# A change to a kernel

A Trainium2 kernel in Tile for eight cores. Each change is traced through the code before it is run; then its result is given, and at the end why.

## The inputs

From the reference program:

~~~python
kernel_name = 'mk_conv_seq_d2_conv_nchw512_3912d8'
~~~

The reference program's inputs, by name, type and shape, before any split over the cores:

~~~text
x: bfloat16 [8, 512, 32, 32]
L0_conv_Wq: bfloat16 [512, 512]
L0_conv_bq: bfloat16 [512]
L0_conv_Wk: bfloat16 [512, 512]
L0_conv_bk: bfloat16 [512]
L0_conv_Wv: bfloat16 [512, 512]
L0_conv_bv: bfloat16 [512]
L0_conv_Wo: bfloat16 [512, 512]
L0_conv_bo: bfloat16 [512]
L0_conv_Wsp: bfloat16 [8, 512]
L0_conv_bsp: bfloat16 [8]
L0_conv_Wse1: bfloat16 [32, 512]
L0_conv_bse1: bfloat16 [32]
L0_conv_Wse2: bfloat16 [512, 32]
L0_conv_bse2: bfloat16 [512]
L0_conv_gamma: bfloat16 [512]
L0_conv_beta: bfloat16 [512]
L1_conv_PE: bfloat16 [32, 32, 32]
L1_conv_Wq: bfloat16 [256, 512]
L1_conv_bq: bfloat16 [256]
L1_conv_Wk: bfloat16 [256, 512]
L1_conv_bk: bfloat16 [256]
L1_conv_Wv: bfloat16 [512, 512]
L1_conv_bv: bfloat16 [512]
L1_conv_W1: bfloat16 [512, 512]
L1_conv_b1: bfloat16 [512]
L1_conv_W2: bfloat16 [512, 512]
L1_conv_b2: bfloat16 [512]
~~~

## The kernel

This version passes the check below.

~~~python
import math
from contextlib import ExitStack
import ml_dtypes
import numpy as np
from concourse import bass, mybir
from concourse.libnrt import PhysicalAddress, get_dma_mask_from_physical, logical_to_physical_core_id
BF = mybir.dt.bfloat16
F32 = mybir.dt.float32
AF = mybir.ActivationFunctionType
OP = mybir.AluOpType
AX = mybir.AxisListType
NT = 8
CT = 4
H = 8
def input_shard_spec():
    return {"x": (("core_a", "core_b", "hbm"), None, None, None)}
def _pool_tables():
    n = np.arange(1024)
    r, c = n // 32, n % 32
    pm = np.zeros((1024, 49), np.float32)
    up = np.zeros((49, 1024), np.float32)
    for i in range(7):
        r0, r1 = math.floor(i * 32 / 7), math.ceil((i + 1) * 32 / 7)
        for j in range(7):
            c0, c1 = math.floor(j * 32 / 7), math.ceil((j + 1) * 32 / 7)
            pm[(r >= r0) & (r < r1) & (c >= c0) & (c < c1), i * 7 + j] = 1.0
    cell = (r * 7 // 32) * 7 + (c * 7 // 32)
    up[cell, n] = 1.0
    return pm, up
SCALE0 = 0.125
SCALE1 = 1.0 / math.sqrt(32.0)
def send_piece(tc, cc, sem, dst_ap, src_ap, first, stores):
    for arm in tc.SwitchCoreId([mybir.EngineType.Pool, mybir.EngineType.SP], n=256):
        rank = arm.logical % 8
        if rank == 0:
            if first:
                cc.wait_entry_barrier(synchronizes=dst_ap(None))
            inc = 0
            for r in range(1, 8):
                src = logical_to_physical_core_id(arm.logical + r, arm.node_id_4, trn_type="TRN2")
                inc += bin(get_dma_mask_from_physical(src, arm.pa.phys)).count("1")
            cc.wait_inc(sem, inc, acquire=dst_ap(None))
            stores()
        else:
            dst = logical_to_physical_core_id(arm.logical - rank, arm.node_id_4, trn_type="TRN2")
            pa = PhysicalAddress.from_phys(dst, node_id=arm.node_id_4)
            cc.remote_dma(dst_ap(rank), src_ap, remote_sem=sem, pid=pa.pnc, routing_id=pa.rid,
                          dma_engine_mask=get_dma_mask_from_physical(arm.pa.phys, dst))
def kernel(tc, ins, outs):
    nc = tc.nc
    out = outs[0]
    pm_np, up_np = _pool_tables()
    pm_d = nc.inline_tensor(np.ascontiguousarray(pm_np.reshape(8, 128, 49).transpose(1, 0, 2)), name="pm_tab")
    up_d = nc.inline_tensor(up_np.astype(ml_dtypes.bfloat16), name="up_tab")
    id_d = nc.inline_tensor(np.eye(128).astype(ml_dtypes.bfloat16), name="id_tab")
    hm_np = np.zeros((128, 2), np.float32)
    for i in range(2):
        hm_np[(np.arange(128) % 64) // 32 == i, i] = 1.0
    hmask_d = nc.inline_tensor(hm_np, name="hmask_tab")
    def mm(*a, **k):
        return tc.keep_in_program_order(nc.tensor.matmul(*a, **k))
    def pin(inst, on=True):
        return tc.keep_in_program_order(inst) if on else inst
    def trn(*a):
        return tc.keep_in_program_order(nc.tensor.transpose(*a))
    with ExitStack() as es:
        cp = es.enter_context(tc.sbuf_pool(name="const", bufs=1))
        ep = es.enter_context(tc.sbuf_pool(name="epool", bufs=14))
        sp = es.enter_context(tc.sbuf_pool(name="small", bufs=2))
        ps_av = es.enter_context(tc.psum_pool(name="ps_av", bufs=1))
        ps0 = ExitStack()
        ps_s = ps0.enter_context(tc.psum_pool(name="ps_s0", bufs=2))
        ps_pj = ps0.enter_context(tc.psum_pool(name="ps_pj", bufs=2))
        def slot(dt=F32):
            return ps_s.tile([128, 2, 512] if dt == F32 else [128, 4, 512], dt, tag="s", name="s")
        bsrc = ["pj"]
        flip = [0]
        def bank(dt=F32):
            shape = [128, 1, 512] if dt == F32 else [128, 2, 512]
            if bsrc[0] == "pj":
                return ps_pj.tile(shape, dt, tag="pj", name="pj")
            if bsrc[0] == "av":
                flip[0] ^= 1
                return ps_av.tile(shape, dt, tag=f"av{flip[0]}", name="pj")
            return slot(dt)
        def accs():
            return [ps_av.tile([128, 512], F32, tag=f"av{j}", name=f"av{j}") for j in range(2)]
        xs = cp.tile([128, CT, 1024], BF, name="xs", tag="tx")
        xin = ins["x"].rearrange("b (t p) h w -> p (b t) (h w)", p=128)
        for t in range(CT):
            (nc.sync if t % 2 == 0 else nc.scalar).dma_start(out=xs[:, t, :], in_=xin[:, t, :])
        wse1 = cp.tile([32, 512], BF, name="wse1")
        nc.sync.dma_start(out=wse1[:], in_=ins["L0_conv_Wse1"][:, :])
        ident = cp.tile([128, 128], BF, name="ident")
        nc.scalar.dma_start(out=ident[:], in_=id_d[:, :])
        wse2 = cp.tile([128, CT, 32], BF, name="wse2")
        nc.scalar.dma_start(out=wse2[:], in_=ins["L0_conv_Wse2"].rearrange("(t p) j -> p t j", p=128))
        wT = {}
        for nm in ["L0_conv_Wq", "L0_conv_Wk", "L0_conv_Wv", "L0_conv_Wo", "L1_conv_Wq", "L1_conv_Wk",
                   "L1_conv_Wv", "L1_conv_W1", "L1_conv_W2"]:
            ro = ins[nm].shape[0]
            w = cp.tile([128, CT, ro], BF, name="wT_" + nm, tag="tw_" + nm)
            nc.sync.dma_start_transpose(out=w[:, :, :], in_=ins[nm][:, :])
            wT[nm] = w
        col = {}
        vcols = {}
        def load_vecs(tag, vecs):
            n = sum(k for _, k in vecs)
            vrow = cp.tile([n, 128], BF, name="vrow" + tag)
            o = 0
            for name, k in vecs:
                if k == 2:
                    for c in range(2):
                        for d in range(2):
                            nc.gpsimd.dma_start(out=vrow[o:o + 2, d * 64 + c * 32:d * 64 + c * 32 + 32],
                                                in_=ins[name].rearrange("(k c d e) -> c d k e", k=2, c=2, d=2)[c, d])
                else:
                    nc.gpsimd.dma_start(out=vrow[o:o + k, :], in_=ins[name].rearrange("(k p) -> k p", p=128))
                col[name] = (tag, o)
                o += k
            return vrow
        def turn_vecs(tag, vrow):
            n = vrow.shape[0]
            p = bank(BF)
            trn(p[:, 0, 0:n], vrow[:, :], ident[0:n, 0:n])
            vcols[tag] = cp.tile([128, n], F32, name="vcol" + tag)
            nc.vector.tensor_copy(vcols[tag][:], p[:, 0, 0:n])
        def vc(name, t, k=1):
            tag, o = col[name]
            return vcols[tag][:, o + t:o + t + k]
        def vcd(name, t):
            tag, o = col[name]
            return vcols[tag][:, bass.ds(t + o, 1)]
        vrow_a = load_vecs("a", [("L0_conv_bse2", 4), ("L0_conv_bq", 4), ("L0_conv_bk", 4)])
        bse1 = cp.tile([32, 1], BF, name="bse1")
        nc.gpsimd.dma_start(out=bse1[:], in_=ins["L0_conv_bse1"].rearrange("(p f) -> p f", f=1))
        wsp = cp.tile([8, 512], BF, name="wsp")
        nc.gpsimd.dma_start(out=wsp[:], in_=ins["L0_conv_Wsp"][:, :])
        rows = cp.tile([1, 512 * 2 + 8], BF, name="rows")
        nc.gpsimd.dma_start(out=rows[:, 1024:1032], in_=ins["L0_conv_bsp"].rearrange("(o f) -> o f", o=1))
        pm = cp.tile([128, NT, 49], F32, name="pm", tag="toT")
        nc.gpsimd.dma_start(out=pm[:], in_=pm_d[:, :, :])
        up = cp.tile([49, 1024], BF, name="up")
        nc.gpsimd.dma_start(out=up[:], in_=up_d[:, :])
        vrow_b = load_vecs("b", [("L0_conv_bv", 4), ("L0_conv_gamma", 4), ("L0_conv_beta", 4), ("L1_conv_b1", 4),
                                 ("L1_conv_b2", 4), ("L1_conv_bq", 2), ("L1_conv_bk", 2)])
        for i, nm in enumerate(["L0_conv_bo", "L1_conv_bv"]):
            nc.gpsimd.dma_start(out=rows[:, 512 * i:512 * (i + 1)], in_=ins[nm].rearrange("(o f) -> o f", o=1))
        hmask = cp.tile([128, 2], F32, name="hmask")
        nc.gpsimd.dma_start(out=hmask[:], in_=hmask_d[:, :])
        k1 = cp.tile([128, 2, 1024], BF, name="k1")
        def load_pe():
            for t in range(2):
                for j in range(4):
                    nc.gpsimd.dma_start(out=k1[32 * j:32 * j + 32, t, :], in_=ins["L1_conv_PE"].rearrange("d h w -> d (h w)"))
        load_pe()
        ones = cp.tile([1, 128], BF, name="ones")
        nc.vector.memset(ones[:], 1.0)
        onesc = cp.tile([128, 1], F32, name="onesc")
        nc.vector.memset(onesc[:], 1.0)
        e8 = cp.tile([1, 128], BF, name="e8")
        nc.vector.memset(e8[:], 0.0)
        nc.vector.memset(e8[:, 8:9], 1.0)
        xpow = cp.tile([128, 1], F32, name="xpow")
        nc.vector.memset(xpow[:], -0.5)
        mrow = cp.tile([128, 1024], BF, name="mrow")
        mv = cp.tile([128, CT, 128], BF, name="mv")
        psum_x = cp.tile([128, CT], F32, name="psum_x")
        xf = cp.tile([128, CT, 1024], BF, name="xf", tag="txf")
        for t in range(CT):
            nc.vector.tensor_scalar(xf[:, t, :], xs[:, t, :], 1.0, 0.0, OP.mult, OP.add, accum_out=psum_x[:, t:t + 1])
        w_ps = slot(BF)
        for t in range(CT):
            trn(w_ps[:, 0, t * 32:(t + 1) * 32], wse1[:, t * 128:(t + 1) * 128], ident[0:32, 0:32])
        for t in range(CT):
            trn(w_ps[0:32, 2, t * 128:(t + 1) * 128], wse2[:, t, :], ident[:, :])
        wse1T = cp.tile([128, CT, 32], BF, name="wse1T")
        nc.scalar.copy(wse1T[:], w_ps[:, 0, 0:128].rearrange("p (t k) -> p t k", t=CT))
        wse2T = cp.tile([32, 512], BF, name="wse2T")
        nc.scalar.copy(wse2T[:], w_ps[0:32, 2, :])
        turn_vecs("a", vrow_a)
        w3_ps = slot(BF)
        for t in range(CT):
            trn(w3_ps[:, 0, t * 8:t * 8 + 8], wsp[:, t * 128:(t + 1) * 128], ident[0:8, 0:8])
        wspT = cp.tile([128, CT, 8], BF, name="wspT")
        nc.scalar.copy(wspT[:], w3_ps[:, 0, 0:32].rearrange("p (t k) -> p t k", t=CT))
        pooled = cp.tile([128, CT], BF, name="pooled")
        nc.vector.tensor_scalar(pooled[:], psum_x[:], 1.0 / 1024, None, OP.mult)
        h_ps = slot()
        for t in range(CT):
            mm(h_ps[0:32, 0, 0:1], wse1T[:, t, :], pooled[:, t:t + 1], start=t == 0, stop=t == CT - 1)
        h1 = cp.tile([32, 1], BF, name="h1")
        nc.vector.tensor_scalar(h1[:], h_ps[0:32, 0, 0:1], bse1[:], 0.0, OP.add, OP.max)
        for t in range(CT):
            mm(h_ps[:, 1, t:t + 1], wse2T[:, t * 128:(t + 1) * 128], h1[:], start=True, stop=True)
        cw = cp.tile([128, CT], F32, name="cw")
        nc.vector.tensor_tensor(cw[:], h_ps[:, 1, 0:CT], vc("L0_conv_bse2", 0, 4), OP.add)
        nc.scalar.activation(cw[:], cw[:], AF.Tanh, scale=0.5)
        nc.vector.tensor_scalar(cw[:], cw[:], 0.5, 0.5, OP.mult, OP.add)
        for t in (0, 3, 1, 2):
            if t == 3:
                nc.scalar.activation(xf[:, t, :], xs[:, t, :], AF.Copy, scale=cw[:, t:t + 1])
            else:
                nc.vector.tensor_scalar(xf[:, t, :], xs[:, t, :], cw[:, t:t + 1], None, OP.mult)
        sp_ps = slot()
        for n in range(NT):
            for t in range(CT):
                mm(sp_ps[:, 0, n * 8:n * 8 + 8], xs[:, t, n * 128:(n + 1) * 128], wspT[:, t, :],
                   start=(n == 0 and t == 0), stop=False, skip_group_check=True)
        for n in range(NT):
            mm(sp_ps[:, 0, n * 8:n * 8 + 8], ones[:, 0:128], rows[:, 1024:1032], start=False, stop=True, skip_group_check=True)
        th = cp.tile([128, 64], F32, name="th")
        nc.scalar.activation(th[:], sp_ps[:, 0, 0:64], AF.Tanh, scale=0.5)
        mgb = cp.tile([49, 8], BF, name="mgb")
        mtok = cp.tile([128, NT, H], F32, name="mtok")
        minv = cp.tile([128, NT, H], F32, name="minv")
        def mask_cells():
            p = bank()
            for n in range(NT):
                mm(p[0:49, 0, 0:8], pm[:, n, :], th[:, n * 8:n * 8 + 8], start=n == 0, stop=n == NT - 1)
            nc.vector.tensor_scalar(mgb[:], p[0:49, 0, 0:8], 0.0, None, OP.is_gt)
        def mask_tokens():
            p = bank()
            for n in range(NT):
                mm(p[:, 0, n * 8:n * 8 + 8], up[:, n * 128:(n + 1) * 128], mgb[:], start=True, stop=True)
            nc.vector.tensor_copy(mtok[:], p[:, 0, 0:64].rearrange("p (n h) -> p n h", n=NT))
            nc.vector.tensor_copy(v0[:, :, :, 64:65], mtok[:].unsqueeze(3))
            nc.vector.tensor_scalar(minv[:], mtok[:], -1.0, 1.0, OP.mult, OP.add)
        def mask_rows():
            nc.vector.memset(mrow[:], 1.0)
            for c in range(2):
                p = bank()
                mm(p[0:8, 0, :], mgb[:], up[:, c * 512:(c + 1) * 512], start=True, stop=True)
                nc.vector.tensor_scalar(mrow[0:8, c * 512:(c + 1) * 512], p[0:8, 0, :], -1.0, 1.0, OP.mult, OP.add)
        qk0 = cp.tile([128, 2, CT, 1024], BF, name="qk0", tag="tqk0")
        q0, k0 = qk0[:, 0], qk0[:, 1]
        v01 = cp.tile([128, NT * H * 65 + NT * 512], BF, name="v01", tag="tv01")
        v0 = v01[:, 0:NT * H * 65].rearrange("p (m h d) -> p m h d", m=NT, h=H)
        v1 = v01[:, NT * H * 65:].rearrange("p (m c) -> p m c", m=NT)
        est = cp.tile([128, 16, 2, 512], BF, name="est", tag="tbig")
        X1 = cp.tile([128, CT, 1024], BF, name="X1")
        qz = cp.tile([128, 2, 2, 1024], BF, name="qz")
        oT = cp.tile([128, CT, 1024], BF, name="oT", tag="toT")
        u9 = cp.tile([128, 512], BF, name="u9")
        bvb = cp.tile([128, 512], BF, name="bvb")
        wqk1 = {}
        dens = cp.tile([128, 128], F32, name="dens")
        denall = dens[:, 0:64].rearrange("p (a t j n) -> p a t j n", a=2, t=CT, j=2)
        tot0 = dens[:, 64:96].rearrange("p (h m j) -> p h m j", h=CT, m=4)
        sum1 = dens[:, 96:128].rearrange("p (h m j) -> p h m j", h=CT, m=4)
        sum0 = cp.tile([128, CT, 4, 2, 2], F32, name="sum0")
        def hsl(a):
            return slice(a * 512, (a + 1) * 512)
        def proj0(p, b, dst, w, bn, t, c, act=False):
            for ct in range(CT):
                mm(p[:, b, :], wT[w][:, ct, t * 128:(t + 1) * 128], xf[:, ct, hsl(c)], start=ct == 0, stop=ct == CT - 1)
            yield
            if act:
                nc.scalar.activation(dst[:, t, hsl(c)], p[:, b, :], AF.Identity, bias=vc(bn, t))
            else:
                nc.vector.tensor_scalar(dst[:, t, hsl(c)], p[:, b, :], vc(bn, t), None, OP.add)
        def q_0(p, b, t, c, act=False):
            return proj0(p, b, q0, "L0_conv_Wq", "L0_conv_bq", t, c, act)
        def k_0(p, b, t, c, act=False):
            return proj0(p, b, k0, "L0_conv_Wk", "L0_conv_bk", t, c, act)
        def v_0(p, b, m):
            for ct in range(CT):
                mm(p[:, b, :], xf[:, ct, m * 128:(m + 1) * 128], wT["L0_conv_Wv"][:, ct, :], start=ct == 0, stop=ct == CT - 1)
            yield
            mb = mtok[:, m, :].unsqueeze(2).to_broadcast([128, H, 64])
            nc.vector.tensor_tensor(v0[:, m, :, 0:64], p[:, b, :].rearrange("p (h d) -> p h d", h=H), mb, OP.mult)
            vdone.add(m)
        vdone = set()
        def mean_rows(p, b):
            xmean = cp.tile([128, CT], BF, name="xmean")
            nc.vector.tensor_tensor(xmean[:], pooled[:], cw[:], OP.mult)
            for t in range(CT):
                for ct in range(CT):
                    mm(p[:, b, t:t + 1], wT["L0_conv_Wv"][:, ct, t * 128:(t + 1) * 128], xmean[:, ct:ct + 1],
                       start=ct == 0, stop=ct == CT - 1)
            yield
            nc.vector.memset(mv[:], 0.0)
            for t in range(CT):
                for j in range(2):
                    nc.vector.tensor_copy(mv[64 * j:64 * j + 64, t, 2 * t + j:2 * t + j + 1], p[64 * j:64 * j + 64, b, t:t + 1])
                nc.vector.tensor_copy(mv[:, t, 8:9], vc("L0_conv_bv", t))
        def u_rows(p, b):
            for ct in range(CT):
                mm(p[:, b, :], mv[:, ct, :], wT["L0_conv_Wo"][:, ct, :], start=ct == 0, stop=False)
            mm(p[:, b, :], e8[:], rows[:, 0:512], start=False, stop=True)
            yield
            nc.vector.tensor_copy(u9[:], p[:, b, :])
        def bv_rows(p, b):
            mm(p[:, b, :], ones[:, 0:128], rows[:, 512:1024], start=True, stop=True)
            yield
            nc.vector.tensor_copy(bvb[:], p[:, b, :])
        def prep_l1():
            for nm in ("L1_conv_Wq", "L1_conv_Wk"):
                w = cp.tile([128, CT, 256], BF, name="wp_" + nm)
                src = wT[nm][:].rearrange("p t (k c d e) -> p t k c d e", k=2, c=2, d=2)
                dst = w[:].rearrange("p t (k d c e) -> p t k d c e", k=2, c=2, d=2)
                for t in range(CT):
                    for k in range(2):
                        for c in range(2):
                            nc.gpsimd.tensor_copy(dst[:, t, k, :, c, :], src[:, t, k, c, :, :])
                wqk1[nm] = w
            start_qk()
        def start_qk():
            for t in range(2):
                for i in range(2):
                    nc.vector.tensor_scalar(qz[:, t, i, :], k1[:, t, :], vc("L1_conv_bq", t), hmask[:, i:i + 1], OP.add, OP.mult)
                nc.vector.tensor_scalar(k1[:, t, :], k1[:, t, :], vc("L1_conv_bk", t), None, OP.add)
        at = {}
        atT = {}
        yn = {}
        def half_tiles(a):
            at[a] = cp.tile([128, 4, 512], BF, name=f"at{a}", tag="tat")
            atT[a] = cp.tile([128, CT, 512], BF, name=f"atT{a}", tag=f"tatT{a}")
            yn[a] = cp.tile([128, 4, 512], BF, name=f"yn{a}", tag="tyn")
        def s_0(u):
            a, t, m = u
            s = slot()
            ms = slice(m * 128, (m + 1) * 128)
            for j in range(2):
                mm(s[:, j, :], k0[64 * j:64 * j + 64, t, ms], q0[64 * j:64 * j + 64, t, hsl(a)], start=True, stop=True)
            e = ep.tile([128, 2, 512], BF, tag="e", name="e")
            nc.scalar.activation(e[:], s[:], AF.Exp, scale=SCALE0)
            return e
        def av_0(a, t, m, e, av):
            for n in range(4):
                for j in range(2):
                    mm(av[j][:, n * 65:n * 65 + 65], e[:, j, n * 128:(n + 1) * 128], v0[:, m, 2 * t + j, :],
                       start=(m == 0 and n == 0), stop=m == NT - 1, skip_group_check=True)
        def fin_0(a, t, av):
            den = denall[:, a, t]
            mi = minv[:, 4 * a:4 * a + 4, 2 * t:2 * t + 2].rearrange("p n h -> p h n")
            mk = mtok[:, 4 * a:4 * a + 4, 2 * t:2 * t + 2].rearrange("p n h -> p h n")
            avv = [av[j][:, 0:260].rearrange("p (n d) -> p n d", n=4) for j in range(2)]
            r = sp.tile([128, 2, 4], F32, tag="r", name="r")
            for j in range(2):
                nc.vector.tensor_tensor(den[:, j], avv[j][:, :, 64], mi[:, j], OP.add)
            nc.vector.reciprocal(r[:], den)
            nc.vector.tensor_tensor(r[:], r[:], mk, OP.mult)
            for j in range(2):
                h = 2 * t + j
                nc.vector.tensor_tensor(at[a][:, :, h * 64:(h + 1) * 64], avv[j][:, :, 0:64],
                                        r[:, j].unsqueeze(2).to_broadcast([128, 4, 64]), OP.mult)
        def tr_at(p, b, a, t):
            for n in range(4):
                trn(p[:, b, n * 128:(n + 1) * 128], at[a][:, n, t * 128:(t + 1) * 128], ident[:])
            yield
            pin(nc.vector.tensor_copy(atT[a][:, t, :], p[:, b, :]), a == 1)
        def wo_ln(p, b, a, n):
            ns = slice((4 * a + n) * 128, (4 * a + n + 1) * 128)
            y = p[:, b, :]
            mm(y, mrow[:, ns], u9[:], start=True, stop=False, skip_group_check=True)
            for ct in range(CT):
                mm(y[:, ct * 128:(ct + 1) * 128], xf[:, ct, ns], ident[:], start=False, stop=False, skip_group_check=True)
            for ct in range(CT):
                if ct == CT - 1 and a == 1:
                    yield
                mm(y, atT[a][:, ct, n * 128:(n + 1) * 128], wT["L0_conv_Wo"][:, ct, :], start=False, stop=ct == CT - 1, skip_group_check=True)
            yield
            yield from norm(y, yn[a][:, n, :], a == 1)
        def norm(y, dst, on=False):
            st = sp.tile([128, 6], F32, tag="st", name="st")
            pin(nc.vector.bn_stats(st[:], y), on)
            mvv = sp.tile([128, 2], F32, tag="mvv", name="mvv")
            pin(nc.vector.bn_aggr(mvv[:], st[:]), on)
            rs = sp.tile([128, 1], F32, tag="rs", name="rs")
            pin(nc.vector.tensor_scalar(rs[:], mvv[:, 1:2], 1e-5, None, OP.add), on)
            nc.gpsimd.tensor_tensor(rs[:], rs[:], xpow[:], OP.pow)
            yield
            pin(nc.vector.tensor_scalar(dst, y, mvv[:, 0:1], rs[:], OP.subtract, OP.mult), on)
        def tr_x1(p, b, a, ct):
            for n in range(4):
                trn(p[:, b, n * 128:(n + 1) * 128], yn[a][:, n, ct * 128:(ct + 1) * 128], ident[:])
            yield
            pin(nc.vector.tensor_scalar(X1[:, ct, hsl(a)], p[:, b, :], vc("L0_conv_gamma", ct), vc("L0_conv_beta", ct), OP.mult, OP.add), a == 1)
        def proj1(p, b, nm, t, c):
            for ct in range(CT):
                mm(p[:, b, :], wqk1[nm][:, ct, t * 128:(t + 1) * 128], X1[:, ct, hsl(c)], start=ct == 0, stop=ct == CT - 1)
        def q_1(p, b, t, c):
            proj1(p, b, "L1_conv_Wq", t, c)
            yield
            for i in range(2):
                qd = qz[:, t, i, hsl(c)]
                nc.vector.scalar_tensor_tensor(qd, p[:, b, :], hmask[:, i:i + 1], qd, OP.mult, OP.add)
        def k_1(p, b, t, c):
            proj1(p, b, "L1_conv_Wk", t, c)
            yield
            nc.vector.tensor_tensor(k1[:, t, hsl(c)], p[:, b, :], k1[:, t, hsl(c)], OP.add)
        def v_1(p, b, m):
            for ct in range(CT):
                mm(p[:, b, :], X1[:, ct, m * 128:(m + 1) * 128], wT["L1_conv_Wv"][:, ct, :], start=ct == 0, stop=ct == CT - 1)
            yield
            pin(nc.vector.tensor_tensor(v1[:, m, :], p[:, b, :], bvb[:], OP.add), m < 4)
        def s_1pair(hp, m, c, e):
            t, i = divmod(hp, 2)
            s = slot()
            ms = slice(m * 128, (m + 1) * 128)
            for j in range(2):
                mm(s[:, j, :], k1[64 * j:64 * j + 64, t, ms], qz[64 * j:64 * j + 64, t, i, hsl(c)], start=True, stop=True)
            nc.scalar.activation(e, s[:], AF.Exp, scale=SCALE1)
        def sums(hp, m, e, part):
            for j in range(2):
                jk = sp.tile([128, 512], BF, tag="jk", name="jk")
                nc.vector.tensor_scalar(jk[:], e[:, j, :], 1.0, 0.0, OP.mult, OP.add, accum_out=sum0[:, hp, m, j, part:part + 1])
        def s_1full(hp, m):
            t, i = divmod(hp, 2)
            ms = slice(m * 128, (m + 1) * 128)
            s = [slot(), slot()]
            for c in range(2):
                for j in range(2):
                    mm(s[j][:, c, :], k1[64 * j:64 * j + 64, t, ms], qz[64 * j:64 * j + 64, t, i, hsl(c)], start=True, stop=True)
            es_ = []
            for j in range(2):
                e = ep.tile([128, 2, 512], BF, tag="e", name="e")
                nc.scalar.activation(e[:], s[j][:], AF.Exp, scale=SCALE1, accum_out=sum1[:, hp, m - 4, j:j + 1])
                es_.append(e)
            return es_
        vn = {}
        def vscale0(hp):
            sm = sp.tile([128, 4, 2], F32, tag="sm", name="sm")
            nc.vector.tensor_tensor(tot0[:, hp], sum0[:, hp, :, :, 0], sum0[:, hp, :, :, 1], OP.add)
            nc.vector.reciprocal(sm[:], tot0[:, hp])
            w = cp.tile([128, 8, 2, 64], BF, tag="tw_L1_conv_W" + "qk"[hp % 2], name="vn")
            nc.vector.tensor_tensor(w[:, 0:4], v1[:, 0:4, hp * 128:(hp + 1) * 128].rearrange("p m (h d) -> p m h d", h=2),
                                    sm[:].unsqueeze(3).to_broadcast([128, 4, 2, 64]), OP.mult)
            vn[hp] = w
        def vscale1(hp, m):
            sm = sp.tile([128, 2], F32, tag="sm1", name="sm1")
            nc.vector.reciprocal(sm[:], sum1[:, hp, m - 4, :])
            nc.vector.tensor_tensor(vn[hp][:, m], v1[:, m, hp * 128:(hp + 1) * 128].rearrange("p (h d) -> p h d", h=2),
                                    sm[:].unsqueeze(2).to_broadcast([128, 2, 64]), OP.mult)
        def av_1(hp, m, ea, eb, av):
            for c in range(2):
                for j, e in enumerate((ea[c], eb[c])):
                    mm(av[c][64 * j:64 * j + 64, :], vn[hp][:, m, j, :], e, start=m == 0, stop=m == NT - 1)
        def fin_1(hp, c, av, act):
            (nc.scalar.copy if act else nc.vector.tensor_copy)(oT[:, hp, hsl(c)], av[c][:])
        def chunk(*work, dt=F32):
            if bsrc[0] != "s" and (dt == F32 or len(work) > 2):
                per = 1 if dt == F32 else 2
                for i in range(0, len(work), per):
                    p = bank(dt)
                    parts = [f(p, b, *args) for b, (f, *args) in enumerate(work[i:i + per])]
                    for g in parts:
                        next(g)
                    for g in parts:
                        for _ in g:
                            pass
                return
            p = bank(dt)
            parts = [f(p, b, *args) for b, (f, *args) in enumerate(work)]
            for g in parts:
                next(g)
            for g in parts:
                for _ in g:
                    pass
        half_tiles(0)
        L0U = [(a, t, m) for a in range(2) for t in range(CT) for m in range(NT)]
        held = {}
        def begin(key, *w, dt=F32):
            def run():
                p = bank(dt)
                held[key] = [f(p, b, *args) for b, (f, *args) in enumerate(w)]
                for g in held[key]:
                    next(g)
            return run
        def step(*keys):
            def run():
                for k in keys:
                    for g in held[k]:
                        next(g, None)
            return run
        def src(to):
            return lambda: bsrc.__setitem__(0, to)
        def work(*w, dt=F32):
            return lambda: chunk(*w, dt=dt)
        bg = {
            0: [work((v_0, 0), (v_0, 1))],
            1: [work((k_0, 1, 0), (k_0, 1, 1))],
            2: [work((q_0, 1, 0), (v_0, 2))],
            3: [work((v_0, 3), (v_0, 4))],
            4: [work((v_0, 5),)],
            5: [work((v_0, 6), (k_0, 2, 0))],
            6: [work((v_0, 7), (k_0, 2, 1))],
            7: [work((q_0, 2, 0),)],
            8: [work((k_0, 3, 0),), lambda: turn_vecs("b", vrow_b)],
            9: [work((k_0, 3, 1),), prep_l1],
            10: [work((q_0, 3, 0),)],
            12: [mask_rows, work((tr_at, 0, 0), (tr_at, 0, 1), dt=BF)],
            13: [work((q_0, 0, 1),)],
            14: [work((mean_rows,),), work((bv_rows,),)],
            15: [work((u_rows,),)],
            16: [lambda: half_tiles(1), work((q_0, 1, 1),)],
            17: [work((tr_at, 0, 2), (tr_at, 0, 3), dt=BF)],
            18: [work((wo_ln, 0, 0),)],
            19: [work((wo_ln, 0, 1),)],
            20: [work((wo_ln, 0, 2),)],
            21: [work((wo_ln, 0, 3),)],
            22: [work((q_0, 2, 1),)],
            23: [work(*[(tr_x1, 0, ct) for ct in range(CT)], dt=BF)],
            24: [work((k_1, 0, 0),)],
            25: [work((q_1, 0, 0),)],
            26: [work((q_0, 3, 1),)],
            27: [work((k_1, 1, 0),)],
            28: [work((q_1, 1, 0),)],
            29: [work((tr_at, 1, 0), (tr_at, 1, 1), dt=BF), work((v_1, 0),)],
            30: [work((tr_at, 1, 2), dt=BF), work((v_1, 1),)],
            31: [work((v_1, 2),)],
            40: [work((k_1, 0, 1),), work((v_1, 4),)],
            41: [work((v_1, 3),), work((v_1, 5),)],
            42: [work((v_1, 6),), work((v_1, 7),)],
            43: [work((q_1, 1, 1),)],
            45: [work((k_1, 1, 1),)],
        }
        def pump(i):
            for f in bg.pop(i, ()):
                f()
        pend = []
        cur = {}
        def do_av0(limit, keep):
            n = 0
            while pend and n < limit and len(pend) > keep and pend[0][2] in vdone:
                a, t, m, e = pend.pop(0)
                if m == 0:
                    if n:
                        pump(ses)
                    cur["av"] = accs()
                av_0(a, t, m, e, cur["av"])
                if m == NT - 1:
                    fin_0(a, t, cur["av"])
                n += 1
        ses = 0
        chunk((q_0, 0, 0), (k_0, 0, 0, True))
        for s_i in range(32):
            for u in L0U[2 * s_i:2 * s_i + 2]:
                pend.append((*u, s_0(u)))
            if s_i == 0:
                mask_cells()
                chunk((k_0, 0, 1, True),)
                mask_tokens()
            do_av0(3, 2)
            pump(ses)
            ses += 1
        ps0.close()
        ps_s = es.enter_context(tc.psum_pool(name="ps_s1", bufs=3))
        bsrc[0] = "s"
        todo = [divmod(k, 4) for k in range(16)]
        def fill(n):
            for hp, m in todo[:n]:
                s_1pair(hp, m, 0, est[:, hp * 4 + m])
            del todo[:n]
        fill(2)
        do_av0(2, 0)
        p = bank()
        held[0] = [wo_ln(p, b, 1, b) for b in range(2)]
        for g in held[0]:
            fill(1)
            next(g)
        bsrc[0] = "av"
        fill(1)
        chunk((tr_at, 1, 3), dt=BF)
        begin(2, (wo_ln, 1, 2))()
        fill(1)
        step(0, 0, 0)()
        fill(1)
        begin(3, (wo_ln, 1, 3))()
        step(2, 3, 2, 3, 2, 3)()
        fill(6)
        chunk(*[(tr_x1, 1, ct) for ct in range(CT)], dt=BF)
        fill(2)
        chunk((q_1, 0, 1))
        fill(1)
        for m in range(4):
            sums(0, m, est[:, m], 0)
        ses = 40
        assert not todo
        assert not pend
        eb = {}
        def av_step(hp, m):
            a0, a1 = (est[:, hp * 4 + m], eb[hp, m]) if m < 4 else eb[hp, m]
            if m < 4:
                av_1(hp, m, (a0[:, 0, :], a1[:, 0, :]), (a0[:, 1, :], a1[:, 1, :]), cur["av"])
            else:
                av_1(hp, m, (a0[:, 0, :], a0[:, 1, :]), (a1[:, 0, :], a1[:, 1, :]), cur["av"])
        for hp in range(CT):
            for s_i in range(2):
                for m in (2 * s_i, 2 * s_i + 1):
                    e = ep.tile([128, 2, 512], BF, tag="e", name="e")
                    s_1pair(hp, m, 1, e[:])
                    eb[hp, m] = e
                    sums(hp, m, e, 1)
                if hp:
                    av_step(hp - 1, 4 + s_i)
                pump(ses)
                ses += 1
            vscale0(hp)
            for m in range(4, 8):
                eb[hp, m] = s_1full(hp, m)
                vscale1(hp, m)
                if hp and m < 6:
                    av_step(hp - 1, m + 2)
                if m == 5:
                    pump(ses)
                    bsrc[0] = "s"
                    if hp:
                        for c in range(2):
                            fin_1(hp - 1, c, cur["av"], False)
                    cur["av"] = accs()
                if hp < CT - 1:
                    sums(hp + 1, m - 4, est[:, hp * 4 + m], 0)
                for mm_ in ({6: (0, 1, 2), 7: (3, 4, 5)} if hp == CT - 1 else {6: (0, 1), 7: (2, 3)}).get(m, ()):
                    av_step(hp, mm_)
                pump(ses)
                ses += 1
        mj = sp.tile([1, 1], F32, tag="mj", name="mj")
        tc.keep_in_program_order(nc.scalar.activation(mj[:], xpow[0:1, :], AF.Mish))
        w1p = slot()
        def w1_q0(cts):
            for ct in cts:
                for oc in range(CT):
                    mm(w1p[:, oc // 2, (oc % 2) * 256:(oc % 2) * 256 + 256], wT["L1_conv_W1"][:, ct, oc * 128:(oc + 1) * 128],
                       oT[:, ct, 0:256], start=ct == 0 and oc % 2 == 0, stop=ct == CT - 1, skip_group_check=True)
        ea, ebb = eb[CT - 1, 6]
        av_1(CT - 1, 6, (ea[:, 0, :], ea[:, 1, :]), (ebb[:, 0, :], ebb[:, 1, :]), cur["av"])
        w1_q0((0,))
        ea, ebb = eb[CT - 1, 7]
        av_1(CT - 1, 7, (ea[:, 0, :], ea[:, 1, :]), (ebb[:, 0, :], ebb[:, 1, :]), cur["av"])
        assert not bg, bg
        for qt, f in enumerate((nc.vector.tensor_copy, nc.vector.tensor_copy, nc.scalar.copy, nc.scalar.copy)):
            f(oT[:, CT - 1, qt * 256:(qt + 1) * 256], cur["av"][qt // 2][:, (qt % 2) * 256:(qt % 2) * 256 + 256])
        w1_q0((1, 2))
        tc.keep_in_program_order(nc.tensor.addr_align(256, 0, 0))
        w1_q0((CT - 1,))
        good = cp.tile([128, 128], F32, name="good")
        cnt = cp.tile([128, 1], F32, name="cnt")
        nc.vector.tensor_scalar(good[:], dens[:], 1e-25, None, OP.is_ge)
        nc.vector.scalar_tensor_tensor(good[:], dens[:], 1e25, good[:], OP.is_le, OP.mult, accum_out=cnt[:])
        fp = slot()
        mm(fp[0:1, 0, 0:1], cnt[:], onesc[:], start=True, stop=True)
        flag = cp.tile([1, 1], mybir.dt.int32, name="flag")
        nc.vector.tensor_scalar(flag[:], fp[0:1, 0, 0:1], 16383.5, None, OP.is_lt)
        def safe_all():
            ssb = cp.tile([128, 1024], F32, name="ssb", tag="tw_L0_conv_Wq")
            e2 = cp.tile([128, 2, 1024], BF, name="e2", tag="tw_L0_conv_Wk")
            e, eT = e2[:, 0, :], e2[:, 1, :]
            fa, fb, fc, fd = (x[:].rearrange("p a n -> p (a n)") for x in (at[1], yn[1], atT[0], atT[1]))
            kst, xst, hst = fa[:, 0:1024], fa[:, 1024:1536], fa[:, 1536:2048]
            bm = [fb[:, 0:1024], fb[:, 1024:2048]]
            vst = fc[:, 0:1040].rearrange("p (m j d) -> p m j d", m=NT, j=2)
            qst, ob, mst, kmb = (fc[:, 1040 + 128 * k:1168 + 128 * k] for k in range(4))
            ynb, xb, qs2 = fd[:, 0:512], fd[:, 512:1024], fd[:, 1024:2048]
            wst = fb[:, 0:512]
            def flat(ap):
                return ap.rearrange("p a n -> p (a n)")
            def four(ap):
                return ap.rearrange("p (a n) -> p a n", a=CT)
            load_pe()
            start_qk()
            with tc.For_i(0, CT) as t:
                nc.scalar.copy(kst, k0[:, bass.ds(t, 1), :].rearrange("p a n -> p (a n)"))
                nc.vector.tensor_copy(vst, v0[:, :, bass.ds(2 * t, 2), :])
                for j in range(2):
                    nc.vector.tensor_scalar(ob, ident[:, bass.ds(2 * t + j, 1)].to_broadcast([128, 128]), -8e9, None, OP.mult)
                    p = slot()
                    for c in range(2):
                        mm(p[:, c, :], ob, mrow[:, hsl(c)], start=True, stop=True)
                    nc.vector.tensor_copy(bm[j], flat(p[:]))
                with tc.For_i(0, NT) as n:
                    nc.scalar.copy(qst, flat(q0[:, bass.ds(t, 1), bass.ds(n * 128, 128)]))
                    for j in range(2):
                        rw = slice(64 * j, 64 * j + 64)
                        s = slot()
                        for c in range(2):
                            mm(s[:, c, :], qst[rw], kst[rw, hsl(c)], start=True, stop=True)
                        nc.vector.tensor_tensor(ssb[:], flat(s[:]), bm[j], OP.add)
                        mx = sp.tile([128, 1], F32, tag="mx", name="mx")
                        nc.vector.tensor_reduce(mx[:], ssb[:], AX.X, OP.max)
                        nc.vector.tensor_scalar(mx[:], mx[:], -SCALE0, None, OP.mult)
                        nc.scalar.activation(e, ssb[:], AF.Exp, bias=mx[:], scale=SCALE0)
                        pt = slot(BF)
                        for mb in range(NT):
                            trn(pt[:, mb // 4, (mb % 4) * 128:(mb % 4) * 128 + 128], e[:, mb * 128:(mb + 1) * 128], ident[:])
                        nc.vector.tensor_copy(eT, flat(pt[:, 0:2, :]))
                        o = accs()[0]
                        for mb in range(NT):
                            mm(o[:, 0:65], eT[:, mb * 128:(mb + 1) * 128], vst[:, mb, j, :], start=mb == 0, stop=mb == NT - 1)
                        r = sp.tile([128, 1], F32, tag="rr", name="rr")
                        nc.vector.tensor_tensor(r[:], o[:, 64:65], flat(minv[:, bass.ds(n, 1), bass.ds(2 * t + j, 1)]), OP.add)
                        nc.vector.reciprocal(r[:], r[:])
                        nc.vector.tensor_tensor(r[:], r[:], flat(mtok[:, bass.ds(n, 1), bass.ds(2 * t + j, 1)]), OP.mult)
                        nc.vector.tensor_scalar(ob[:, 64 * j:64 * j + 64], o[:, 0:64], r[:], None, OP.mult)
                    pt = slot(BF)
                    trn(pt[:, 0, 0:128], ob, ident[:])
                    nc.vector.tensor_copy(hm[:, bass.ds(t, 1), bass.ds(n * 128, 128)], pt[:, 0:1, 0:128])
            with tc.For_i(0, NT) as n:
                ns = bass.ds(n * 128, 128)
                nc.scalar.copy(four(xst), xf[:, :, ns])
                nc.scalar.copy(four(hst), hm[:, :, ns])
                nc.scalar.copy(mst, mrow[:, ns])
                y = slot()[:, 0, :]
                mm(y, mst, u9[:], start=True, stop=False, skip_group_check=True)
                for ct in range(CT):
                    mm(y[:, ct * 128:(ct + 1) * 128], xst[:, ct * 128:(ct + 1) * 128], ident[:], start=False, stop=False, skip_group_check=True)
                for ct in range(CT):
                    mm(y, hst[:, ct * 128:(ct + 1) * 128], wT["L0_conv_Wo"][:, ct, :], start=False, stop=ct == CT - 1, skip_group_check=True)
                for _ in norm(y, ynb):
                    pass
                pt = slot(BF)
                for ct in range(CT):
                    trn(pt[:, 0, ct * 128:(ct + 1) * 128], ynb[:, ct * 128:(ct + 1) * 128], ident[:])
                for ct in range(CT):
                    nc.vector.tensor_scalar(xb[:, ct * 128:(ct + 1) * 128], pt[:, 0, ct * 128:(ct + 1) * 128],
                                            vc("L0_conv_gamma", ct), vc("L0_conv_beta", ct), OP.mult, OP.add)
                nc.scalar.copy(X1[:, :, ns], four(xb))
                p = slot()
                for w, nm in enumerate(("L1_conv_Wq", "L1_conv_Wk")):
                    for t in range(2):
                        for ct in range(CT):
                            mm(p[:, 0, (2 * w + t) * 128:(2 * w + t) * 128 + 128], wqk1[nm][:, ct, t * 128:(t + 1) * 128],
                               xb[:, ct * 128:(ct + 1) * 128], start=w + t + ct == 0, stop=ct == CT - 1, skip_group_check=True)
                for ct in range(CT):
                    mm(p[:, 1, :], xb[:, ct * 128:(ct + 1) * 128], wT["L1_conv_Wv"][:, ct, :], start=ct == 0, stop=ct == CT - 1)
                pq, pk = (p[:, 0, 256 * w:256 * w + 256].rearrange("p (t n) -> p t n", t=2) for w in range(2))
                for i in range(2):
                    qd = qz[:, :, i, ns]
                    nc.vector.scalar_tensor_tensor(qd, pq, hmask[:, i:i + 1], qd, OP.mult, OP.add)
                nc.vector.tensor_tensor(k1[:, :, ns], pk, k1[:, :, ns], OP.add)
                nc.vector.tensor_tensor(v1[:, bass.ds(n, 1), :], p[:, 1:2, :], bvb[:].unsqueeze(1), OP.add)
            qv = qz[:].rearrange("p t i n -> p (t i) n")
            with tc.For_i(0, 2) as t:
                nc.scalar.copy(kst, flat(k1[:, bass.ds(t, 1), :]))
                with tc.For_i(0, 2) as i:
                    nc.scalar.copy(qs2, flat(qv[:, bass.ds(2 * t + i, 1), :]))
                    nc.vector.memset(ssb[:], 0.0)
                    with tc.For_i(0, NT) as m:
                        nc.scalar.copy(kmb, kst[:, bass.ds(m * 128, 128)])
                        for j in range(2):
                            s = slot()
                            for c in range(2):
                                mm(s[:, c, :], kmb[64 * j:64 * j + 64], qs2[64 * j:64 * j + 64, hsl(c)], start=True, stop=True)
                            mx = sp.tile([128, 1], F32, tag="mx", name="mx")
                            nc.vector.tensor_reduce(mx[:], flat(s[:]), AX.X, OP.max)
                            nc.vector.tensor_scalar(mx[:], mx[:], -SCALE1, None, OP.mult)
                            sm = sp.tile([128, 1], F32, tag="rr", name="rr")
                            nc.scalar.activation(e2[:, j, :], flat(s[:]), AF.Exp, bias=mx[:], scale=SCALE1, accum_out=sm[:])
                            nc.vector.reciprocal(sm[:], sm[:])
                            nc.vector.tensor_scalar(ob[:, 64 * j:64 * j + 64], flat(v1[:, bass.ds(m, 1), bass.ds((4 * t + 2 * i + j) * 64, 64)]),
                                                    sm[:], None, OP.mult)
                        o = slot()
                        for j in range(2):
                            for c in range(2):
                                mm(o[64 * j:64 * j + 64, c, :], ob[:, 64 * j:64 * j + 64], e2[:, j, hsl(c)], start=True, stop=True)
                        nc.vector.tensor_tensor(ssb[:], ssb[:], flat(o[:]), OP.add)
                    nc.vector.tensor_copy(flat(oT[:, bass.ds(2 * t + i, 1), :]), ssb[:])
            for w, src in (("L1_conv_W1", oT), ("L1_conv_W2", hm)):
                with tc.For_i(0, CT) as oc:
                    nc.vector.tensor_copy(four(wst), wT[w][:, :, bass.ds(oc * 128, 128)])
                    p = slot()
                    for ct in range(CT):
                        mm(p[:, 0, :], wst[:, ct * 128:(ct + 1) * 128], src[:, ct, 0:512], start=ct == 0, stop=ct == CT - 1)
                    if src is oT:
                        nc.scalar.activation(flat(hm[:, bass.ds(oc, 1), 0:512]), p[:, 0, :], AF.Mish, bias=vcd("L1_conv_b1", oc))
                    else:
                        nc.vector.scalar_tensor_tensor(flat(fin[0][:, bass.ds(oc, 1), :]), p[:, 0, 0:256], vcd("L1_conv_b2", oc),
                                                       flat(X1[:, bass.ds(oc, 1), 0:256]), OP.add, OP.add)
        hm = cp.tile([128, CT, 1024], BF, name="hm", tag="tx")
        fin01 = cp.tile([128, 2, CT, 256], BF, name="fin01", tag="tw_L0_conv_Wv")
        fin = [fin01[:, 0], fin01[:, 1]]
        big = cp.tile([128, 2, 7, CT, 256], BF, name="recv01", tag="tbig")
        rt = [[ep.tile([128, CT, 256], BF, tag="e", name="recv") for _ in range(7)] for _ in range(2)]
        recv = [[big[:, q, r] for r in range(7)] for q in range(2)] + [[x[:] for x in q] for q in rt]
        def quarter(w, src, qt, ocs, evac):
            p = slot()
            qs = slice(qt * 256, (qt + 1) * 256)
            for ct in range(CT):
                for i, oc in enumerate(ocs):
                    mm(p[:, i // 2, (i % 2) * 256:(i % 2) * 256 + 256], wT[w][:, ct, oc * 128:(oc + 1) * 128], src[:, ct, qs],
                       start=ct == 0 and i % 2 == 0, stop=ct == CT - 1, skip_group_check=True)
            for i, oc in enumerate(ocs):
                evac(oc, qs, p[:, i // 2, (i % 2) * 256:(i % 2) * 256 + 256])
        def w1(qt):
            quarter("L1_conv_W1", oT, qt, range(CT), lambda oc, qs, po: nc.scalar.activation(
                hm[:, oc, qs], po, AF.Mish, bias=vc("L1_conv_b1", oc)))
        def w2(qt, ocs=range(CT)):
            quarter("L1_conv_W2", hm, qt, ocs, lambda oc, qs, po: nc.vector.scalar_tensor_tensor(
                fin[qt][:, oc, :], po, vc("L1_conv_b2", oc), X1[:, oc, qs], OP.add, OP.add))
        with tc.collective(replica_groups=[list(range(8))], shared_outs=[big[:]] + [x[:] for q in rt for x in q], sems=6) as cc:
            npiece = [0]
            def send(qt, ocs=range(CT)):
                qs = slice(qt * 256, (qt + 1) * 256)
                os_ = slice(ocs[0], ocs[-1] + 1)
                def stores():
                    for r in range(8):
                        nc.sync.dma_start(
                            out=out[r].rearrange("(t p) h w -> p t (h w)", p=128)[:, os_, qs],
                            in_=fin[qt][:, os_] if r == 0 else recv[qt][r - 1][:, os_])
                def dst(rank):
                    if rank is None:
                        return [big[:, qt, :, os_]] if qt < 2 else [x[:, os_] for x in recv[qt]]
                    return recv[qt][rank - 1][:, os_].rearrange("p t n -> p (t n)")
                send_piece(tc, cc, cc.sems[npiece[0]], dst, fin[qt][:, os_].rearrange("p t n -> p (t n)"), npiece[0] == 0, stores)
                npiece[0] += 1
            for oc in range(CT):
                nc.scalar.activation(hm[:, oc, 0:256], w1p[:, oc // 2, (oc % 2) * 256:(oc % 2) * 256 + 256],
                                     AF.Mish, bias=vc("L1_conv_b1", oc))
            w2(0, (0, 1))
            w1(1)
            w2(0, (2, 3))
            bad = nc.values_load(flag[0:1, 0:1], min_val=0, max_val=1,
                                 skip_runtime_bounds_check_because="the flag is a comparison result, 0 or 1")
            with tc.If(bad > 0, preferred_fallthrough_block=False):
                safe_all()
            fin23 = cp.tile([128, 2, CT, 256], BF, name="fin23", tag="tat")
            fin += [fin23[:, 0], fin23[:, 1]]
            send(0, (0, 1))
            send(0, (2, 3))
            w2(1, (0, 1))
            w2(1, (2, 3))
            send(1)
            w1(2)
            w1(3)
            w2(2, (0, 1))
            w2(2, (2, 3))
            send(2)
            w2(3, (0, 1))
            send(3, (0, 1))
            w2(3, (2, 3))
            send(3, (2, 3))
~~~

## The check

Each version is built for the chip and then run in the instruction-level simulator with its race detector on. The run must end, and the outputs must be finite and agree with the reference within bounds. A version can fail by a data race, a semaphore race, a deadlock, NaN or inf, wrong values, a read of memory that it has not written, or a refusal by the build. The simulator fills memory that was never written with NaN and refuses most reads of bytes that still belong to an earlier tile. Tile gives a tile its slot at its first write; tiles of one tag take their slots in the order in which the code first writes them, while other ready work may be reordered; a deadlock over slots is found when the kernel is built.

## Change 1, to the kernel above

~~~diff
--- before.py
+++ after.py
@@ -630,11 +630,6 @@
         ea, ebb = eb[CT - 1, 7]
         av_1(CT - 1, 7, (ea[:, 0, :], ea[:, 1, :]), (ebb[:, 0, :], ebb[:, 1, :]), cur["av"])
         assert not bg, bg
-        for qt, f in enumerate((nc.vector.tensor_copy, nc.vector.tensor_copy, nc.scalar.copy, nc.scalar.copy)):
-            f(oT[:, CT - 1, qt * 256:(qt + 1) * 256], cur["av"][qt // 2][:, (qt % 2) * 256:(qt % 2) * 256 + 256])
-        w1_q0((1, 2))
-        tc.keep_in_program_order(nc.tensor.addr_align(256, 0, 0))
-        w1_q0((CT - 1,))
         good = cp.tile([128, 128], F32, name="good")
         cnt = cp.tile([128, 1], F32, name="cnt")
         nc.vector.tensor_scalar(good[:], dens[:], 1e-25, None, OP.is_ge)
@@ -642,7 +637,16 @@
         fp = slot()
         mm(fp[0:1, 0, 0:1], cnt[:], onesc[:], start=True, stop=True)
         flag = cp.tile([1, 1], mybir.dt.int32, name="flag")
-        nc.vector.tensor_scalar(flag[:], fp[0:1, 0, 0:1], 16383.5, None, OP.is_lt)
+        def evac_last(qt, f):
+            pin(f(oT[:, CT - 1, qt * 256:(qt + 1) * 256], cur["av"][qt // 2][:, (qt % 2) * 256:(qt % 2) * 256 + 256]))
+        evac_last(0, nc.vector.tensor_copy)
+        evac_last(2, nc.scalar.copy)
+        pin(nc.vector.tensor_scalar(flag[:], fp[0:1, 0, 0:1], 16383.5, None, OP.is_lt))
+        evac_last(1, nc.vector.tensor_copy)
+        evac_last(3, nc.scalar.copy)
+        w1_q0((1, 2))
+        tc.keep_in_program_order(nc.tensor.addr_align(256, 0, 0))
+        w1_q0((CT - 1,))
         def safe_all():
             ssb = cp.tile([128, 1024], F32, name="ssb", tag="tw_L0_conv_Wq")
             e2 = cp.tile([128, 2, 1024], BF, name="e2", tag="tw_L0_conv_Wk")
@@ -756,17 +760,13 @@
                                 mm(o[64 * j:64 * j + 64, c, :], ob[:, 64 * j:64 * j + 64], e2[:, j, hsl(c)], start=True, stop=True)
                         nc.vector.tensor_tensor(ssb[:], ssb[:], flat(o[:]), OP.add)
                     nc.vector.tensor_copy(flat(oT[:, bass.ds(2 * t + i, 1), :]), ssb[:])
-            for w, src in (("L1_conv_W1", oT), ("L1_conv_W2", hm)):
-                with tc.For_i(0, CT) as oc:
-                    nc.vector.tensor_copy(four(wst), wT[w][:, :, bass.ds(oc * 128, 128)])
-                    p = slot()
-                    for ct in range(CT):
-                        mm(p[:, 0, :], wst[:, ct * 128:(ct + 1) * 128], src[:, ct, 0:512], start=ct == 0, stop=ct == CT - 1)
-                    if src is oT:
-                        nc.scalar.activation(flat(hm[:, bass.ds(oc, 1), 0:512]), p[:, 0, :], AF.Mish, bias=vcd("L1_conv_b1", oc))
-                    else:
-                        nc.vector.scalar_tensor_tensor(flat(fin[0][:, bass.ds(oc, 1), :]), p[:, 0, 0:256], vcd("L1_conv_b2", oc),
-                                                       flat(X1[:, bass.ds(oc, 1), 0:256]), OP.add, OP.add)
+            with tc.For_i(0, CT) as oc:
+                nc.vector.tensor_copy(four(wst), wT["L1_conv_W1"][:, :, bass.ds(oc * 128, 128)])
+                p = slot()
+                for ct in range(CT):
+                    mm(p[:, 0, 0:256], wst[:, ct * 128:(ct + 1) * 128], oT[:, ct, 0:256], start=ct == 0, stop=ct == CT - 1)
+                nc.scalar.activation(flat(hm[:, bass.ds(oc, 1), 0:256]), p[:, 0, 0:256], AF.Mish, bias=vcd("L1_conv_b1", oc))
+            tc.keep_in_program_order(nc.scalar.activation(mj[:], xpow[0:1, :], AF.Mish))
         hm = cp.tile([128, CT, 1024], BF, name="hm", tag="tx")
         fin01 = cp.tile([128, 2, CT, 256], BF, name="fin01", tag="tw_L0_conv_Wv")
         fin = [fin01[:, 0], fin01[:, 1]]
@@ -788,7 +788,7 @@
         def w2(qt, ocs=range(CT)):
             quarter("L1_conv_W2", hm, qt, ocs, lambda oc, qs, po: nc.vector.scalar_tensor_tensor(
                 fin[qt][:, oc, :], po, vc("L1_conv_b2", oc), X1[:, oc, qs], OP.add, OP.add))
-        with tc.collective(replica_groups=[list(range(8))], shared_outs=[big[:]] + [x[:] for q in rt for x in q], sems=6) as cc:
+        with tc.collective(replica_groups=[list(range(8))], shared_outs=[big[:]] + [x[:] for q in rt for x in q], sems=7) as cc:
             npiece = [0]
             def send(qt, ocs=range(CT)):
                 qs = slice(qt * 256, (qt + 1) * 256)
@@ -807,20 +807,21 @@
             for oc in range(CT):
                 nc.scalar.activation(hm[:, oc, 0:256], w1p[:, oc // 2, (oc % 2) * 256:(oc % 2) * 256 + 256],
                                      AF.Mish, bias=vc("L1_conv_b1", oc))
-            w2(0, (0, 1))
-            w1(1)
-            w2(0, (2, 3))
             bad = nc.values_load(flag[0:1, 0:1], min_val=0, max_val=1,
                                  skip_runtime_bounds_check_because="the flag is a comparison result, 0 or 1")
             with tc.If(bad > 0, preferred_fallthrough_block=False):
                 safe_all()
             fin23 = cp.tile([128, 2, CT, 256], BF, name="fin23", tag="tat")
             fin += [fin23[:, 0], fin23[:, 1]]
+            w2(0, (0, 1))
             send(0, (0, 1))
+            w1(1)
+            w2(0, (2, 3))
             send(0, (2, 3))
             w2(1, (0, 1))
+            send(1, (0, 1))
             w2(1, (2, 3))
-            send(1)
+            send(1, (2, 3))
             w1(2)
             w1(3)
             w2(2, (0, 1))
~~~

### Trace

1. The hunks in order.
 - Hunk 1 takes the four oT evacuations, `w1_q0((1, 2))`, `addr_align` and `w1_q0((CT - 1,))` from before `good`/`cnt`/`fp`.
 - Hunk 2 puts them after the `fp` matmul through `evac_last`, pinned, in order 0, 2, flag, 1, 3. It touches av0, av1, oT, the `s` slots and `flag`.
 - Hunk 3 shrinks the tail of `safe_all` to W1 on hm columns 0:256, drops W2 and fin[0], and adds a Mish write of `mj`.
 - Hunk 4 sets sems to 7.
 - Hunk 5 moves the flag load and the If ahead of `w2(0, ...)` and `w1(1)`, interleaves the sends, and splits send(1) in two.

2. Do the names resolve? `pin(inst, on=True)` is a kernel-level function, so `pin(f(...))` pins. `evac_last` reads `cur["av"]` when called; the last assignment is at hp=3, m=5, `cur["av"] = accs()`, and nothing later rebinds it. In `safe_all`, the loop name `src` is gone and no remaining line there uses it. `hm` and `mj` are both bound before `safe_all()` is called.

3. Evacuation indices. qt=0 reads av[0] columns 0:256 into oT[:,3,0:256]; qt=1 reads av[0] 256:512; qt=2 reads av[1] 0:256; qt=3 reads av[1] 256:512. All 1024 columns of oT[:,3] are covered. Vector touches only av0 and Scalar only av1, each tile being one 2 KiB bank. The PSUM collision rule of the Trainium skill concerns one bank × quadrant, and the two engines are in different banks here. The preceding `av_1(CT - 1, 7, ...)` writes are separated from them by Tile's dependencies.

4. Can the new matmul order lock up on slots? `ps_s1` has 3 slots of 2 banks, 6 in all, plus av0 and av1, making 8. w1p takes its slot at `w1_q0((0,))`, between av_1 m=6 and m=7, and keeps it. Then fp's first write takes a second slot, freed by an earlier s tile whose Exp needs only the score matmuls. w1p and fp occupy two of three, and fp is released by the flag comparison. The earlier s tiles wait on no later taker, so fp gets its slot.

5. Can the pinned order form a cycle? The matmul order is av_1(3,7), fp, w1_q0((1,2)), w1_q0((3,)). fp needs `cnt`, which needs `dens`. Its parts denall, tot0 and sum1 come from fin_0, vscale0 and the Exp of s_1full, none of which needs fp. Vector order is evac 0, flag, evac 1. The flag needs fp; `good` and `cnt` are unpinned and need neither evacuation. Scalar order is mj, evac 2, evac 3. Every edge points forward in the code, so no cycle arises.

6. Does fp disturb the open w1p accumulation? The Trainium skill states that a starting matmul clears the written bits of its whole bank on the quadrants it writes. fp sits in another slot, hence another bank. For w1p, ct=0 started oc 0 and 2 with start, then oc 1 and 3 found clear bits and overwrote. ct=1, 2 and 3 add without start. The sum holds four terms in the same tile as before.

7. w1_q0 reads oT[:, ct, 0:256]. ct=0, 1, 2 come from `fin_1`, the last at hp=3, m=5 for hp-1=2. ct=3 comes from evac 0, now traced before `w1_q0((CT - 1,))`. Nothing is read early.

8. The flag path: is `flag` written before it is loaded? `pin(nc.vector.tensor_scalar(flag[:], ...))` stands before `values_load`. Only the load's place changed, and Tile adds the wait.

9. Now the slow path, if taken. On entry hm[:, :, 0:256] holds the four Mish results from w1p, and no w2 has run. `safe_all` uses hm as its head buffer for all 1024 columns: each is written in the (t, n) loops, then read through `hst`. It rewrites X1, qz, k1, v1 and oT. The tail then writes hm[:, oc, 0:256] for oc=0..3 from `p[:, 0, 0:256]`, with four stationary blocks of wst and oT[:, ct, 0:256]. After the If, `w2(0, ...)` reads those columns and the new X1; `w1(1)` fills 256:512 from the new oT before w2(1). fin[0] therefore comes from repaired data without the removed W2 loop. Columns 256:1024 still hold head data until w1(1), w1(2) and w1(3) overwrite them; each w2(qt) reads only its own quarter.

10. The fast path: hm quarter 0 comes from w1p, w2(0) follows, and w1(1) precedes w2(1). This is the same arithmetic as before.

11. The tags. fin01 shares `tw_L0_conv_Wv`; its first write is now after the If. Wv's last readers are v_0 and mean_rows, far earlier, and `safe_all` does not read it. ssb and e2 take the Wq and Wk tags inside the If as before. fin23 shares `tat` with at[1], which `safe_all` uses as fa; its first write, in w2(2), comes later than the If. hm takes `tx` at the Mish writes before the If; xs is not read by `safe_all`, which uses xf.

12. The extra `mj` activation: mj is a [1,1] tile of `sp`, first written before the block, and xpow[0:1] was set by memset. Output and input are both F32 in SBUF, legal for Scalar. It repeats the earlier instruction, now at the end of the branch. No other tile has tag mj, so keeping it longer blocks nobody.

13. Semaphore count: send(0,(0,1)) takes 0, send(0,(2,3)) 1, send(1,(0,1)) 2, send(1,(2,3)) 3, send(2) 4, send(3,(0,1)) 5, send(3,(2,3)) 6. That is seven, matching `sems=7`, with a separate semaphore for each piece. Each waits for the increments of 7 senders, one remote_dma per sender per piece.

14. Shapes for the split: os_ = 0:2 or 2:4 of big[:, 1, r], giving [128, 2, 256], contiguous, flattened to 512. fin[1][:, os_] flattens to 512 too. `dst(None)` gives big[:, 1, :, os_], exactly what the seven senders write. The stores cover both halves of quarter 1 for r=0..7.

15. Could an earlier send overwrite est, or e tiles still being read, on rank 0? The first send follows the If on Pool and SP. The branch waits on the flag, hence on fp, which follows every av_1 on the PE queue; the Trainium skill says matmuls complete in program order. On each rank its own readers of est and the e tiles have then finished, which alone does not hold back the peers' writes. The entry barrier with `first` still sits at piece 0, on big. The builder's handling of the other shared outs is not printed; the late pieces still come after this barrier.

16. Is a send reading fin[0][:, 0:2] while w2(0,(2,3)) writes columns 2:4? Those bytes are disjoint. Rank 0 blocking on piece 0 holds Pool or SP only; w1(1) and later work need PE, Scalar and Vector, so peers and rank 0 progress.

17. Weighing: no fault was met. The riskiest new access is w2(0) reading hm after a taken slow path, closed by `nc.scalar.activation(flat(hm[:, bass.ds(oc, 1), 0:256]), ...)`. Next is the pinned flag between the evacuations, closed by the forward order in step 5. The forecast is that it passes.

Verdict before the run: it passes the check (chance of passing: 88 in 100).

### Result

The version passed the check.

## Why change 1 passed

A near version deadlocked:

~~~text
concourse.bass_interp.DeadlockException: Deadlock detected!
Tile s_2539 (needed by I-2524, BassTileLoopBlock from kernel.py::667) is waiting for a slot of tag 's' (without tag= or offset=, a tile's tag is its name) of pool 'ps_s1' (bufs=3); only 1 of that tag's slots is held (by s_2442), but this control-flow block can't start until as many are free as its body uses.
If the tiles on a line above must be live at the same time, raise bufs= for their tag or give some of them another tag.
Core 0 deadlocked waiting for tile slot s_2539 (space=PSUM, bytes=524288, tag=Some("s_ps_s1_1626")) in instruction I-2524
[cut]
~~~

From that version to this one:

~~~diff
--- before.py
+++ after.py
@@ -761,5 +761,10 @@
                         nc.vector.tensor_tensor(ssb[:], ssb[:], flat(o[:]), OP.add)
                     nc.vector.tensor_copy(flat(oT[:, bass.ds(2 * t + i, 1), :]), ssb[:])
-            w1_q0(range(CT))
+            with tc.For_i(0, CT) as oc:
+                nc.vector.tensor_copy(four(wst), wT["L1_conv_W1"][:, :, bass.ds(oc * 128, 128)])
+                p = slot()
+                for ct in range(CT):
+                    mm(p[:, 0, 0:256], wst[:, ct * 128:(ct + 1) * 128], oT[:, ct, 0:256], start=ct == 0, stop=ct == CT - 1)
+                nc.scalar.activation(flat(hm[:, bass.ds(oc, 1), 0:256]), p[:, 0, 0:256], AF.Mish, bias=vcd("L1_conv_b1", oc))
             tc.keep_in_program_order(nc.scalar.activation(mj[:], xpow[0:1, :], AF.Mish))
         hm = cp.tile([128, CT, 1024], BF, name="hm", tag="tx")
@@ -800,4 +805,7 @@
                 send_piece(tc, cc, cc.sems[npiece[0]], dst, fin[qt][:, os_].rearrange("p t n -> p (t n)"), npiece[0] == 0, stores)
                 npiece[0] += 1
+            for oc in range(CT):
+                nc.scalar.activation(hm[:, oc, 0:256], w1p[:, oc // 2, (oc % 2) * 256:(oc % 2) * 256 + 256],
+                                     AF.Mish, bias=vc("L1_conv_b1", oc))
             bad = nc.values_load(flag[0:1, 0:1], min_val=0, max_val=1,
                                  skip_runtime_bounds_check_because="the flag is a comparison result, 0 or 1")
@@ -806,7 +814,4 @@
             fin23 = cp.tile([128, 2, CT, 256], BF, name="fin23", tag="tat")
             fin += [fin23[:, 0], fin23[:, 1]]
-            for oc in range(CT):
-                nc.scalar.activation(hm[:, oc, 0:256], w1p[:, oc // 2, (oc % 2) * 256:(oc % 2) * 256 + 256],
-                                     AF.Mish, bias=vc("L1_conv_b1", oc))
             w2(0, (0, 1))
             send(0, (0, 1))
~~~

The easiest place to break is slot tag `s` of `ps_s1`, which has `bufs=3`. `w1p` takes one slot before the If, and the loops of `safe_all` call `slot()` themselves. The message gives the deciding rule: this control-flow block cannot start until as many slots of the tag are free as its body uses.

In the near version `safe_all` ended with `w1_q0(range(CT))`, which writes `w1p` inside the branch, and the Mish reads of `w1p` stood after the If. So `w1p` stayed live across every loop. The message reports one slot held, by `s_2442`, while the loop block waits for `s_2539`. The message does not name `w1p`, but the code leaves no other holder: `fp` is last read by the flag comparison before the If, so among the `s` tiles written before the If only `w1p` still has accesses to come.

This version closes both uses. `nc.scalar.activation(hm[:, oc, 0:256], w1p[:, oc // 2, ...` now stands before `values_load`, and the slow path recomputes the quarter in its own `p = slot()` and writes hm there. The last access to `w1p` thus precedes the If, its slot is released, and all three can be free. The kernel before the change had the same protection: its Mish reads also preceded the If. `w2(0, ...)` after the If then reads hm as either path left it. Whether the simulated data took the slow path is not shown.

On a chip. No chip run of this version is shown, and a pass in the simulator leaves that open.

The trace in hindsight. The forecast was right. Step 9 came nearest: it places the Mish results before the If and finds the recomputed quarter in the branch, but only for values. Step 4 counted three slots correctly and tested `w1p` only against fp; no step tested it against the loop blocks of `safe_all`, the place where the near version locked.

Step 8 is false in "Only the load's place changed": the comparison that writes `flag` moved too, ahead of `evac_last(1, nc.vector.tensor_copy)`, and became pinned. Its close, write before load, stands.

Step 16 is loose in "Rank 0 blocking on piece 0 holds Pool or SP only": `cc.wait_inc` by default executes nothing and holds no engine. Later accesses to the acquired buffers wait for the count, here the stores that `nc.sync` issues. Its conclusion, that PE, Scalar and Vector work goes on, stands.

Step 15 left the handling of the other shared outs open as unprinted; the pass reports no race there in the simulator.

To carry over. When an If with loops moves across the readers of a PSUM tile, or its body starts using that tile, check that the tile's last access comes before the If, or that its tag keeps enough slots free for the loops (a higher `bufs=` or another tag), because a loop block that does not use that tile waits until as many slots of its tag are free as its body uses.
